# Spectral mixing and inverse transform of the second layer rewritten around packed tensor-engine tiles, with new weight, staging and output buffers

A Trainium2 kernel in Tile, reviewed for correctness before it was run.

## The reference

~~~python
import numpy as np
import jax
import jax.numpy as jnp
def _softmax(x, axis=-1):
    return jax.nn.softmax(x, axis=axis)
def _gelu(x):
    return jax.nn.gelu(x, approximate=True)
def _silu(x):
    return jax.nn.silu(x)
def _sigmoid(x):
    return jax.nn.sigmoid(x)
def _layernorm(x, axis=-1, eps=1e-5):
    m = jnp.mean(x, axis=axis, keepdims=True)
    v = jnp.var(x, axis=axis, keepdims=True)
    return (x - m) / jnp.sqrt(v + eps)
def _scatter_add(tgt, idx, src, axis=0):
    return tgt.at[idx].add(src)
def _segment_sum(src, seg, n):
    return jax.ops.segment_sum(src, seg, n)
kernel_name = 'mk_conv_preact_d2_conv_nchw64_e1c7c7'
def setup_inputs(seed: int = 0):
    np.random.seed(seed)
    _w = jnp.asarray
    def _rec_inputs():
        import jax
        import jax.numpy as jnp
        _gk = jax.random.key(seed)
        x = -0.0006537 + 1.001 * jax.random.normal(jax.random.fold_in(_gk, 1), (4, 64, 96, 96), jnp.float32)
        return x
    x = _rec_inputs()
    def _L0_conv_setup():
        import jax, jax.numpy as jnp
        import numpy as np
        key = jax.random.key(seed)
        ks = jax.random.split(key, 10)
        B, C, H, W = (4, 64, 96, 96)
        C8 = C // 8
        R = C // 16
        s = 0.05
        return {'x': jax.random.normal(ks[0], (B, C, H, W), dtype=jnp.float32), 'wq': jax.random.normal(ks[1], (C8, C), dtype=jnp.float32) * s, 'bq': jnp.zeros((C8,), dtype=jnp.float32), 'wk': jax.random.normal(ks[2], (C8, C), dtype=jnp.float32) * s, 'bk': jnp.zeros((C8,), dtype=jnp.float32), 'wv': jax.random.normal(ks[3], (C, C), dtype=jnp.float32) * s, 'bv': jnp.zeros((C,), dtype=jnp.float32), 'ca_w1': jax.random.normal(ks[4], (R, C), dtype=jnp.float32) * s, 'ca_w2': jax.random.normal(ks[5], (C, R), dtype=jnp.float32) * s}
    _L0_conv_all = _L0_conv_setup()
    _L0_conv_in = {k: v for k, v in _L0_conv_all.items() if k in ('wq', 'bq', 'wk', 'bk', 'wv', 'bv', 'ca_w1', 'ca_w2', )}
    del _L0_conv_all
    def _L1_conv_setup():
        import jax, jax.numpy as jnp
        import numpy as np
        key = jax.random.key(seed)
        ks = jax.random.split(key, 5)
        B, C_in, C_out, H, W, k = (16, 64, 64, 256, 256, 16)
        scale = 1.0 / (C_in * C_out)
        return {'u': jax.random.normal(ks[0], (B, C_in, H, W), dtype=jnp.float32), 'W_pos_re': scale * jax.random.normal(ks[1], (C_in, C_out, k, k), dtype=jnp.float32), 'W_pos_im': scale * jax.random.normal(ks[2], (C_in, C_out, k, k), dtype=jnp.float32), 'W_neg_re': scale * jax.random.normal(ks[3], (C_in, C_out, k, k), dtype=jnp.float32), 'W_neg_im': scale * jax.random.normal(ks[4], (C_in, C_out, k, k), dtype=jnp.float32)}
    _L1_conv_all = _L1_conv_setup()
    _L1_conv_in = {k: v for k, v in _L1_conv_all.items() if k in ('W_pos_re', 'W_pos_im', 'W_neg_re', 'W_neg_im', )}
    del _L1_conv_all
    return {
        "x": x,
        "L0_conv_wq": _L0_conv_in["wq"],
        "L0_conv_bq": _L0_conv_in["bq"],
        "L0_conv_wk": _L0_conv_in["wk"],
        "L0_conv_bk": _L0_conv_in["bk"],
        "L0_conv_wv": _L0_conv_in["wv"],
        "L0_conv_bv": _L0_conv_in["bv"],
        "L0_conv_ca_w1": _L0_conv_in["ca_w1"],
        "L0_conv_ca_w2": _L0_conv_in["ca_w2"],
        "L1_conv_W_pos_re": _L1_conv_in["W_pos_re"],
        "L1_conv_W_pos_im": _L1_conv_in["W_pos_im"],
        "L1_conv_W_neg_re": _L1_conv_in["W_neg_re"],
        "L1_conv_W_neg_im": _L1_conv_in["W_neg_im"],
    }
def reference(x, L0_conv_wq, L0_conv_bq, L0_conv_wk, L0_conv_bk, L0_conv_wv, L0_conv_bv, L0_conv_ca_w1, L0_conv_ca_w2, L1_conv_W_pos_re, L1_conv_W_pos_im, L1_conv_W_neg_re, L1_conv_W_neg_im):
    import jax
    import jax.numpy as jnp
    def _L0_conv_ref(x, wq, bq, wk, bk, wv, bv, ca_w1, ca_w2):
        import jax, jax.numpy as jnp
        import numpy as np
        B, C, H, W = x.shape
        N = H * W
        q = jnp.einsum('bchw,oc->bohw', x, wq) + bq[None, :, None, None]
        k = jnp.einsum('bchw,oc->bohw', x, wk) + bk[None, :, None, None]
        v = jnp.einsum('bchw,oc->bohw', x, wv) + bv[None, :, None, None]
        Q = q.reshape(B, -1, N)
        K = k.reshape(B, -1, N)
        V = v.reshape(B, C, N)
        energy = jnp.einsum('bcn,bcm->bnm', Q, K)
        att = jax.nn.sigmoid(energy)
        out = jnp.einsum('bcm,bnm->bcn', V, att).reshape(B, C, H, W)
        out = out + x
        avg = out.mean(axis=(2, 3))
        mx = out.max(axis=(2, 3))
        def mlp(f):
            h = jax.nn.relu(jnp.einsum('bc,rc->br', f, ca_w1))
            return jnp.einsum('br,cr->bc', h, ca_w2)
        scale = jax.nn.sigmoid(mlp(avg) + mlp(mx))
        return out * scale[:, :, None, None]
    def _L1_conv_ref(u, W_pos_re, W_pos_im, W_neg_re, W_neg_im):
        import jax, jax.numpy as jnp
        import numpy as np
        B, C_in, H, W = u.shape
        C_out = W_pos_re.shape[1]
        k = W_pos_re.shape[2]
        W_half = W // 2 + 1
        k_h = min(k, H // 2)
        k_w = min(k, W_half)
        R_pos = (W_pos_re + 1j * W_pos_im)[:, :, :k_h, :k_w]
        R_neg = (W_neg_re + 1j * W_neg_im)[:, :, :k_h, :k_w]
        u_hat = jnp.fft.rfft2(u, norm='ortho')
        top = jnp.einsum('bchw,cohw->bohw', u_hat[:, :, :k_h, :k_w], R_pos)
        bot = jnp.einsum('bchw,cohw->bohw', u_hat[:, :, H - k_h:, :k_w], R_neg)
        v_hat = jnp.zeros((B, C_out, H, W_half), dtype=u_hat.dtype)
        v_hat = v_hat.at[:, :, :k_h, :k_w].set(top)
        v_hat = v_hat.at[:, :, H - k_h:, :k_w].set(bot)
        return jnp.fft.irfft2(v_hat, s=(H, W), norm='ortho')
    def _gn(v, G=32, eps=1e-5):
        B_, C_, H_, W_ = v.shape
        g = v.reshape(B_, G, C_ // G, H_, W_)
        m = jnp.mean(g, axis=(2, 3, 4), keepdims=True)
        s = jnp.var(g, axis=(2, 3, 4), keepdims=True)
        return ((g - m) / jnp.sqrt(s + eps)).reshape(v.shape)
    def _ln_c(v, eps=1e-6):
        m = jnp.mean(v, axis=1, keepdims=True)
        s = jnp.var(v, axis=1, keepdims=True)
        return (v - m) / jnp.sqrt(s + eps)
    def _ln_t(v, eps=1e-5):
        m = jnp.mean(v, axis=-1, keepdims=True)
        s = jnp.var(v, axis=-1, keepdims=True)
        return (v - m) / jnp.sqrt(s + eps)
    def _to_tokens(v):
        B_, C_, H_, W_ = v.shape
        return v.reshape(B_, C_, H_ * W_).transpose(0, 2, 1)
    def _from_tokens(t, like):
        B_, C_, H_, W_ = like.shape
        return t.transpose(0, 2, 1).reshape(B_, C_, H_, W_)
    x = x + _L0_conv_ref(_gn(x), L0_conv_wq, L0_conv_bq, L0_conv_wk, L0_conv_bk, L0_conv_wv, L0_conv_bv, L0_conv_ca_w1, L0_conv_ca_w2)
    x = x + _L1_conv_ref(_gn(x), L1_conv_W_pos_re, L1_conv_W_pos_im, L1_conv_W_neg_re, L1_conv_W_neg_im)
    return x
~~~

## The kernel before

This version passed the check below.

~~~python
from contextlib import ExitStack
import concourse.bass as bass
import concourse.tile as tile
from concourse import mybir
from concourse.masks import make_identity
from concourse._compat import with_exitstack
F32 = mybir.dt.float32
F32R = mybir.dt.float32r
AF = mybir.ActivationFunctionType
ALU = mybir.AluOpType
AX = mybir.AxisListType
PSUM = bass.MemoryType.PSUM
P = 128
B, C, H, W = 4, 64, 96, 96
N = H * W
NPAIR = B // 2
C8 = C // 8
R = C // 16
KW = 16
KH = 32
NB = 512
NBLK = N // NB
NCH = N // P
BURST = 6
PART = 3
WKH = 2
GN_EPS = 1e-5
@with_exitstack
def tile_kernel(ctx: ExitStack, tc: tile.TileContext, x, wqT, bq, wkT, bk, wvT, bv,
                w1T, w2T, spec, fw, fh, gh, gw, pairavg, low, out):
    nc = tc.nc
    xf = x.rearrange("b c h w -> (b c) (h w)")
    outf = out.rearrange("b c h w -> (b c) (h w)")
    const = ctx.enter_context(tc.tile_pool(name="const", bufs=1))
    xpool = ctx.enter_context(tc.tile_pool(name="xpool", bufs=1))
    small = ctx.enter_context(tc.tile_pool(name="small", bufs=2))
    xs = []
    for p in range(NPAIR):
        xt = xpool.tile([P, N], F32, tag=f"x{p}", name=f"x{p}")
        for s in range(4):
            cols = bass.ts(s, N // 4)
            nc.sync.dma_start(xt[:, cols], xf[bass.ts(p, P), cols])
        xs.append(xt)
    ident = const.tile([P, P], F32, tag="ident", name="ident")
    make_identity(nc, ident)
    pav = const.tile([P, P], F32, tag="pav", name="pav")
    nc.scalar.dma_start(pav, pairavg)
    nhalf = const.tile([P, 1], F32, tag="nhalf", name="nhalf")
    nc.vector.memset(nhalf, -0.5)
    def rep_weights(wT, bias, name):
        wt = const.tile([P, P], F32, tag=name, name=name)
        bt = const.tile([P, 1], F32, tag=name + "b", name=name + "b")
        nc.vector.memset(wt, 0.0)
        nc.vector.memset(bt, 0.0)
        for r in range(4):
            b = r % 2
            for g in range(4):
                o = 32 * r + 8 * g
                nc.scalar.dma_start(wt[b * C:(b + 1) * C, o:o + C8], wT)
                nc.scalar.dma_start(bt[o:o + C8, :], bias)
        return wt, bt
    wq_sb, bq_sb = rep_weights(wqT, bq, "wq")
    wk_sb, bk_sb = rep_weights(wkT, bk, "wk")
    low_sb = const.tile([P, 2], F32, tag="low", name="low_sb")
    nc.scalar.dma_start(low_sb, low)
    wv_sb = const.tile([P, P], F32, tag="wv", name="wv")
    w1_sb = const.tile([P, 2 * R], F32, tag="w1", name="w1")
    w2_sb = const.tile([2 * R, P], F32, tag="w2", name="w2")
    bv_sb = const.tile([P, 2, C], F32, tag="bv", name="bv")
    nc.vector.memset(wv_sb, 0.0)
    nc.vector.memset(w1_sb, 0.0)
    nc.vector.memset(w2_sb, 0.0)
    for b in range(2):
        nc.scalar.dma_start(wv_sb[b * C:(b + 1) * C, b * C:(b + 1) * C], wvT)
        nc.scalar.dma_start(w1_sb[b * C:(b + 1) * C, b * R:(b + 1) * R], w1T)
        nc.scalar.dma_start(w2_sb[b * R:(b + 1) * R, b * C:(b + 1) * C], w2T)
        nc.scalar.dma_start(bv_sb[:, b, :], bv.to_broadcast([P, C]))
    fw_sb = const.tile([W, 3 * KW], F32, tag="fw", name="fw_sb")
    fh_sb = const.tile([H, 2, 3 * KH], F32, tag="fh", name="fh_sb")
    gh_sb = const.tile([2 * KH, H], F32, tag="gh", name="gh_sb")
    gw_sb = const.tile([2 * KW, W], F32, tag="gw", name="gw_sb")
    nc.scalar.dma_start(fw_sb, fw)
    nc.scalar.dma_start(fh_sb, fh)
    nc.scalar.dma_start(gh_sb, gh)
    nc.scalar.dma_start(gw_sb, gw)
    turn = [0]
    def evacuate(dst, src):
        turn[0] ^= 1
        if turn[0]:
            nc.vector.tensor_copy(dst, src)
        else:
            nc.scalar.copy(dst, src)
    def bn(stats, xt, s):
        nc.vector.bn_stats(stats[:, s, :], xt[:, bass.ts(s, NB)])
    def group_stats(stats, pool, tag, name):
        mv = small.tile([P, 2], F32, tag="mv", name=f"mv_{name}")
        nc.vector.bn_aggr(mv, stats.rearrange("p s k -> p (s k)"))
        pm = pool.tile([P, NB], F32, tag=tag, name=f"pm_{name}")
        nc.tensor.matmul(pm[:, 0:1], pav, mv[:, 0:1], start=True, stop=True)
        mr = small.tile([P, 2], F32, tag="mr", name=f"mr_{name}")
        nc.vector.tensor_copy(mr[:, 0:1], pm[:, 0:1])
        d = small.tile([P, 1], F32, tag="d", name=f"d_{name}")
        nc.vector.tensor_tensor(d, mv[:, 0:1], mr[:, 0:1], ALU.subtract)
        t = small.tile([P, 1], F32, tag="t", name=f"t_{name}")
        nc.vector.scalar_tensor_tensor(t, d, d, mv[:, 1:2], ALU.mult, ALU.add)
        pv = pool.tile([P, NB], F32, tag=tag, name=f"pv_{name}")
        nc.tensor.matmul(pv[:, 0:1], pav, t, start=True, stop=True)
        ve = small.tile([P, 1], F32, tag="ve", name=f"ve_{name}")
        nc.vector.tensor_scalar(ve, pv[:, 0:1], GN_EPS, None, ALU.add)
        nc.gpsimd.tensor_tensor(mr[:, 1:2], ve, nhalf, ALU.pow)
        return mr
    def normalize(dst, src, mr):
        nc.vector.tensor_scalar(dst, src, mr[:, 0:1], mr[:, 1:2], ALU.subtract, ALU.mult)
    stats1 = []
    with tc.tile_pool(name="xn", bufs=1) as xnp, \
            tc.tile_pool(name="kv", bufs=1) as kvp, \
            tc.tile_pool(name="q", bufs=2) as qp, \
            tc.tile_pool(name="att", bufs=2) as attp, \
            tc.tile_pool(name="ps_s", bufs=1, space=PSUM) as ps_s, \
            tc.tile_pool(name="ps_a", bufs=2, space=PSUM) as ps_a:
        eb = [ps_s.tile([P, PART, NB], F32, tag=f"e{i}", name=f"e{i}") for i in range(2)]
        def halves(src, bias, name):
            u = qp.tile([P, NB], F32, tag="full", name=f"full_{name}")
            h = qp.tile([P, NB], F32R, tag="high", name=f"high_{name}")
            nc.vector.tensor_scalar(u, src, bias, None, ALU.add)
            nc.vector.tensor_copy(h, u)
            return u, h
        def low_or_high(dst, u, h, is_low):
            nc.vector.scalar_tensor_tensor(dst, h.bitcast(F32), is_low, u, ALU.mult, ALU.add)
        for p in range(NPAIR):
            xt = xs[p]
            stats = small.tile([P, NBLK, 6], F32, tag="stats", name=f"stats0_{p}")
            for s in range(NBLK):
                bn(stats, xt, s)
            mr = group_stats(stats, ps_a, "a", f"l0_{p}")
            xn = xnp.tile([P, N], F32, tag="xn", name=f"xn_{p}")
            kT = kvp.tile([P, NCH // 2, P], F32R, tag="kT", name=f"kT_{p}")
            vT = kvp.tile([P, NCH, P], F32, tag="vT", name=f"vT_{p}")
            for s in range(NBLK):
                cols = bass.ts(s, NB)
                normalize(xn[:, cols], xt[:, cols], mr)
                pp = eb[s % 2]
                nc.tensor.matmul(pp[:, 0, :], wk_sb, xn[:, cols], start=True, stop=True)
                for i in range(4):
                    j = 4 * s + i
                    nc.tensor.matmul(pp[:, 1, bass.ts(i, P)], xn[:, bass.ts(j, P)], wv_sb,
                                     start=True, stop=True)
                ku, kh = halves(pp[:, 0, :], bk_sb, f"k_{p}_{s}")
                for e in range(2):
                    rows = slice(64 * e, 64 * e + 64)
                    of_e = [t[rows, :].rearrange("p (a e m) -> p a e m", e=2, m=P)[:, :, e, :]
                            for t in (ku, kh)]
                    low_or_high(kT[rows, 2 * s:2 * s + 2, :], *of_e, low_sb[rows, 1:2])
                nc.vector.tensor_tensor(
                    vT[:, 4 * s:4 * s + 4, :],
                    pp[:, 1, :].rearrange("p (i m) -> p i m", m=P),
                    bv_sb.rearrange("p b c -> p (b c)").unsqueeze(1).to_broadcast([P, 4, P]),
                    ALU.add)
            sums = small.tile([P, NBLK], F32, tag="sums", name=f"sums_{p}")
            maxs = small.tile([P, NBLK], F32, tag="maxs", name=f"maxs_{p}")
            def project_q(n):
                pq = ps_a.tile([P, NB], F32, tag="a", name=f"pq_{p}_{n}")
                nc.tensor.matmul(pq, wq_sb, xn[:, bass.ts(n, NB)], start=True, stop=True)
                qu, qh = halves(pq, bq_sb, f"q_{p}_{n}")
                q = qp.tile([P, NB], F32R, tag="q", name=f"q_{p}_{n}")
                low_or_high(q, qu, qh, low_sb[:, 0:1])
                return q
            def energies(n, g, q):
                for i in range(BURST):
                    t = BURST * g + i
                    r = 32 * (t % 4)
                    nc.tensor.matmul(eb[i // PART][:, i % PART, :], kT[r:r + 32, t // 4, :],
                                     q[r:r + 32, :], start=True, stop=True)
                at = attp.tile([P, BURST, NB], F32, tag="att", name=f"at_{p}_{n}_{g}")
                for h in range(BURST // PART):
                    nc.scalar.activation(at[:, bass.ts(h, PART), :], eb[h], AF.Sigmoid)
                return at
            def values(acc, g, at):
                for i in range(BURST):
                    j, b = (BURST * g + i) // 2, i % 2
                    half = slice(b * C, (b + 1) * C)
                    nc.tensor.matmul(acc[half, :], vT[:, j, half], at[:, i, :],
                                     start=(j == 0), stop=(j == NCH - 1))
            bursts = 2 * NCH // BURST
            q = project_q(0)
            at = energies(0, 0, q)
            for n in range(NBLK):
                acc = ps_a.tile([P, NB], F32, tag="a", name=f"acc_{p}_{n}")
                for g in range(bursts):
                    nxt = None
                    if g + 1 < bursts:
                        nxt = energies(n, g + 1, q)
                    elif n + 1 < NBLK:
                        q = qn
                        nxt = energies(n + 1, 0, q)
                    values(acc, g, at)
                    at = nxt
                    if g == bursts - 4 and n + 1 < NBLK:
                        qn = project_q(n + 1)
                blk = xn[:, bass.ts(n, NB)]
                nc.vector.scalar_tensor_tensor(blk, acc, 1.0, blk, ALU.mult, ALU.add,
                                               accum_out=sums[:, n:n + 1])
                nc.vector.tensor_reduce(maxs[:, n:n + 1], blk, AX.X, ALU.max)
            f = small.tile([P, 2], F32, tag="f", name=f"f_{p}")
            tot = small.tile([P, 1], F32, tag="tot", name=f"tot_{p}")
            nc.vector.tensor_reduce(tot, sums, AX.X, ALU.add)
            nc.vector.tensor_scalar(f[:, 0:1], tot, 1.0 / N, None, ALU.mult)
            nc.vector.tensor_reduce(f[:, 1:2], maxs, AX.X, ALU.max)
            ph = ps_a.tile([P, NB], F32, tag="a", name=f"ph_{p}")
            nc.tensor.matmul(ph[:2 * R, 0:2], w1_sb, f, start=True, stop=True)
            hid = small.tile([2 * R, 2], F32, tag="hid", name=f"hid_{p}")
            nc.vector.tensor_scalar(hid, ph[:2 * R, 0:2], 0.0, None, ALU.max)
            pg = ps_a.tile([P, NB], F32, tag="a", name=f"pg_{p}")
            nc.tensor.matmul(pg[:, 0:2], w2_sb, hid, start=True, stop=True)
            gsum = small.tile([P, 1], F32, tag="gsum", name=f"gsum_{p}")
            nc.vector.tensor_reduce(gsum, pg[:, 0:2], AX.X, ALU.add)
            gate = small.tile([P, 1], F32, tag="gate", name=f"gate_{p}")
            nc.scalar.activation(gate, gsum, AF.Sigmoid)
            stats = const.tile([P, NBLK, 6], F32, tag=f"stats1_{p}", name=f"stats1_{p}")
            for s in range(NBLK):
                cols = bass.ts(s, NB)
                nc.vector.scalar_tensor_tensor(xt[:, cols], xn[:, cols], gate, xt[:, cols],
                                               ALU.mult, ALU.add)
                bn(stats, xt, s)
            stats1.append(stats)
    with tc.tile_pool(name="big", bufs=1) as big, \
            tc.tile_pool(name="wspec", bufs=3) as wp, \
            tc.tile_pool(name="strip", bufs=3) as sp, \
            tc.tile_pool(name="ps1", bufs=8, space=PSUM) as ps:
        def bank(name):
            return ps.tile([P, NB], F32, tag="b", name=name)
        u = big.tile([P, KH, KW, 3, B], F32, tag="u", name="u")
        for p in range(NPAIR):
            mr = group_stats(stats1[p], ps, "b", f"l1_{p}")
            xT = big.tile([W, H, P], F32, tag="t48", name=f"xT_{p}")
            for g in range(H // 4):
                strip = sp.tile([P, 4, W], F32, tag="strip", name=f"strip_{p}_{g}")
                normalize(strip.rearrange("p h w -> p (h w)"),
                          xs[p][:, bass.ts(g, 4 * W)], mr)
                pt = bank(f"pt_{p}_{g}")
                for i in range(4):
                    nc.tensor.transpose(pt[:W, bass.ts(i, P)], strip[:, i, :], ident)
                evacuate(xT[:, 4 * g:4 * g + 4, :],
                         pt[:W, :].rearrange("w (h m) -> w h m", m=P))
            a = big.tile([H, 2, KW, 3, C], F32, tag="t24", name=f"a_{p}")
            for g in range(P // 8):
                pa = bank(f"pa_{p}_{g}")
                for i in range(8):
                    nc.tensor.matmul(pa[:H, bass.ts(i, 3 * KW)], xT[:, :, 8 * g + i], fw_sb,
                                     start=True, stop=True)
                b, c0 = 8 * g // C, 8 * g % C
                evacuate(a[:, b, :, :, c0:c0 + 8].rearrange("h k s c -> h c s k"),
                         pa[:H, :8 * 3 * KW].rearrange("h (c s k) -> h c s k", s=3, k=KW))
            for b in range(2):
                for g in range(KW // 4):
                    pu = bank(f"pu_{p}_{b}_{g}")
                    for i in range(4):
                        kw = 4 * g + i
                        o = pu[:, bass.ts(i, 3 * KH)]
                        nc.tensor.matmul(
                            o, a[:, b, kw, 1:3, :].rearrange("h s c -> h (s c)"),
                            fh_sb[:, 0, :], start=True, stop=False)
                        nc.tensor.matmul(
                            o, a[:, b, kw, 0:2, :].rearrange("h s c -> h (s c)"),
                            fh_sb[:, 1, :], start=False, stop=True)
                    evacuate(
                        u[:, :, 4 * g:4 * g + 4, :, 2 * p + b].rearrange("q h k s -> q k s h"),
                        pu[:, :4 * 3 * KH].rearrange("q (k s h) -> q k s h", s=3, h=KH))
        v = big.tile([C, B, KW, 3, KH], F32, tag="t24", name="v")
        for g in range(KH // WKH):
            wt = wp.tile([P, WKH, KW, C], F32, tag="wt", name=f"wt_{g}")
            nc.sync.dma_start(wt.rearrange("q h k o -> q (h k o)"), spec[g])
            for i in range(WKH):
                kh = WKH * g + i
                pv = bank(f"pv_{kh}")
                for kw in range(KW):
                    nc.tensor.matmul(pv[:C, bass.ts(kw, 3 * B)], wt[:, i, kw, :],
                                     u[:, kh, kw, :, :].rearrange("q s b -> q (s b)"),
                                     start=True, stop=True)
                evacuate(v[:, :, :, :, kh].rearrange("o b k s -> o k s b"),
                         pv[:C, :KW * 3 * B].rearrange("o (k s b) -> o k s b", s=3, b=B))
        for p in range(NPAIR):
            vt = big.tile([2 * KH, 2, 2, KW, C], F32, tag="u", name=f"vt_{p}")
            for b in range(2):
                for e in range(2):
                    for g in range(KW // 8):
                        pt = bank(f"pvt_{p}_{b}_{e}_{g}")
                        for i in range(8):
                            nc.tensor.transpose(
                                pt[:2 * KH, bass.ts(i, C)],
                                v[:, 2 * p + b, 8 * g + i, 1 - e:3 - e, :]
                                .rearrange("o s h -> o (s h)"),
                                ident[:C, :C])
                        evacuate(vt[:, b, e, 8 * g:8 * g + 8, :],
                                 pt[:2 * KH, :].rearrange("q (k o) -> q k o", o=C))
            z = big.tile([2 * KW, H, P], F32, tag="t48", name=f"z_{p}")
            for g in range(P // 4):
                pz = bank(f"pz_{p}_{g}")
                for i in range(4):
                    b, o = (4 * g + i) // C, (4 * g + i) % C
                    nc.tensor.matmul(pz[:2 * KW, bass.ts(i, H)],
                                     vt[:, b, :, :, o].rearrange("q e k -> q (e k)"), gh_sb,
                                     start=True, stop=True)
                evacuate(z[:, :, 4 * g:4 * g + 4].rearrange("q h m -> q m h"),
                         pz[:2 * KW, :4 * H].rearrange("q (m h) -> q m h", h=H))
            for g in range(H // 4):
                py = bank(f"py_{p}_{g}")
                for i in range(4):
                    nc.tensor.matmul(py[:, bass.ts(i, W)], z[:, 4 * g + i, :], gw_sb,
                                     start=True, stop=True)
                cols = bass.ts(g, 4 * W)
                nc.vector.tensor_tensor(xs[p][:, cols], py[:, :4 * W], xs[p][:, cols], ALU.add)
                if g % 4 == 3:
                    cols = bass.ts(g // 4, 16 * W)
                    nc.sync.dma_start(outf[bass.ts(p, P), cols], xs[p][:, cols])
def _constants():
    import numpy as np
    kh = np.r_[0:KH // 2, H - KH // 2:H]
    kw = np.arange(KW)
    tw = 2 * np.pi * ((np.arange(W)[:, None] * kw) % W) / W
    th = 2 * np.pi * ((np.arange(H)[:, None] * kh) % H) / H
    cw, sw, ch, sh = np.cos(tw), np.sin(tw), np.cos(th), np.sin(th)
    ortho = 1.0 / np.sqrt(H * W)
    fw = np.concatenate([-sw, cw, sw], 1) * ortho
    fh = np.stack([np.concatenate([-sh, ch, sh], 1), np.concatenate([ch, sh, -ch], 1)], 1)
    gh = np.concatenate([ch.T, sh.T], 0)
    twice = np.where(kw == 0, 1.0, 2.0)[:, None] * ortho
    gw = np.concatenate([twice * cw.T, -twice * sw.T], 0)
    pairavg = np.kron(np.eye(P // 2), np.full((2, 2), 0.5))
    row = np.arange(P)
    low = -np.stack([row // 8 % 2, row // 16 % 2], 1)
    named = {"fw": fw, "fh": fh, "gh": gh, "gw": gw, "pairavg": pairavg, "low": low}
    return {k: np.ascontiguousarray(a, dtype=np.float32) for k, a in named.items()}
def kernel(**inputs):
    import numpy as np
    import concourse.bacc as bacc
    from concourse.bass_utils import run_bass_kernel_spmd
    given = {k: np.asarray(a) for k, a in inputs.items()}
    l0 = {k[len("L0_conv_"):]: a for k, a in given.items() if k.startswith("L0_conv_")}
    rows = [np.stack([given[f"L1_conv_W_{s}_re"], given[f"L1_conv_W_{s}_im"]])
            .transpose(3, 0, 1, 4, 2) for s in ("pos", "neg")]
    spec = np.concatenate(rows).reshape(KH // WKH, WKH, P, KW, C).transpose(0, 2, 1, 3, 4)
    sent = {
        "x": given["x"],
        "wqT": l0["wq"].T, "bq": l0["bq"].reshape(C8, 1),
        "wkT": l0["wk"].T, "bk": l0["bk"].reshape(C8, 1),
        "wvT": l0["wv"].T, "bv": l0["bv"].reshape(1, C),
        "w1T": l0["ca_w1"].T, "w2T": l0["ca_w2"].T,
        "spec": spec.reshape(KH // WKH, P, WKH * KW * C),
        **_constants(),
    }
    nc = bacc.Bacc("TRN2", target_bir_lowering=False, num_devices=1)
    arrays, args = {}, []
    for name, a in sent.items():
        arrays[f"in_{name}_dram"] = np.ascontiguousarray(a)
        args.append(nc.dram_tensor(f"in_{name}_dram", a.shape, mybir.dt.from_np(a.dtype),
                                   kind="ExternalInput").ap())
    args.append(nc.dram_tensor("out_0_dram", (B, C, H, W), F32, kind="ExternalOutput").ap())
    with tile.TileContext(nc) as tc:
        tile_kernel(tc, *args)
    r = run_bass_kernel_spmd(nc, [arrays], core_ids=[0])
    return r.results[0]["out_0_dram"]
~~~

## The change

The change reworks the second layer from the spectral product to the stores. Each frequency row's product now uses the 12 columns of `u` as a 32-wide stationary operand, so four `kh` rows fill four column tiles of one PSUM bank and come out already transposed. Small DMAs then place the rows into one `vt` tile that covers both image pairs, which replaces the PE transposes. The inverse H and W transforms run as 64-row and 32-row tiles on replicated `gh_sb` and `gw_sb`, and the weight tiles get eight buffers so that loads run ahead.

~~~diff
--- before.py
+++ after.py
@@ -22,9 +22,9 @@
 NBLK = N // NB
 NCH = N // P
 BURST = 6
 PART = 3
-WKH = 2
+UPAD = 32 - 3 * B
 GN_EPS = 1e-5
 @with_exitstack
 def tile_kernel(ctx: ExitStack, tc: tile.TileContext, x, wqT, bq, wkT, bk, wvT, bv,
                 w1T, w2T, spec, fw, fh, gh, gw, pairavg, low, out):
@@ -76,14 +76,16 @@
         nc.scalar.dma_start(w2_sb[b * R:(b + 1) * R, b * C:(b + 1) * C], w2T)
         nc.scalar.dma_start(bv_sb[:, b, :], bv.to_broadcast([P, C]))
     fw_sb = const.tile([W, 3 * KW], F32, tag="fw", name="fw_sb")
     fh_sb = const.tile([H, 2, 3 * KH], F32, tag="fh", name="fh_sb")
-    gh_sb = const.tile([2 * KH, H], F32, tag="gh", name="gh_sb")
-    gw_sb = const.tile([2 * KW, W], F32, tag="gw", name="gw_sb")
+    gh_sb = const.tile([P, H], F32, tag="gh", name="gh_sb")
+    gw_sb = const.tile([P, W], F32, tag="gw", name="gw_sb")
     nc.scalar.dma_start(fw_sb, fw)
     nc.scalar.dma_start(fh_sb, fh)
-    nc.scalar.dma_start(gh_sb, gh)
-    nc.scalar.dma_start(gw_sb, gw)
+    for r in range(2):
+        nc.scalar.dma_start(gh_sb[bass.ts(r, 2 * KH), :], gh)
+    for r in range(4):
+        nc.scalar.dma_start(gw_sb[bass.ts(r, 2 * KW), :], gw)
     turn = [0]
     def evacuate(dst, src):
         turn[0] ^= 1
         if turn[0]:
@@ -223,14 +225,17 @@
                                                ALU.mult, ALU.add)
                 bn(stats, xt, s)
             stats1.append(stats)
     with tc.tile_pool(name="big", bufs=1) as big, \
-            tc.tile_pool(name="wspec", bufs=3) as wp, \
+            tc.tile_pool(name="wspec", bufs=8) as wp, \
             tc.tile_pool(name="strip", bufs=3) as sp, \
+            tc.tile_pool(name="vm", bufs=3) as vmp, \
             tc.tile_pool(name="ps1", bufs=8, space=PSUM) as ps:
         def bank(name):
             return ps.tile([P, NB], F32, tag="b", name=name)
-        u = big.tile([P, KH, KW, 3, B], F32, tag="u", name="u")
+        ut = big.tile([P, KH * KW * 3 * B + UPAD], F32, tag="u", name="u")
+        nc.vector.memset(ut[:, KH * KW * 3 * B:], 0.0)
+        u = ut[:, :KH * KW * 3 * B].rearrange("q (h k s b) -> q h k s b", k=KW, s=3, b=B)
         for p in range(NPAIR):
             mr = group_stats(stats1[p], ps, "b", f"l1_{p}")
             xT = big.tile([W, H, P], F32, tag="t48", name=f"xT_{p}")
             for g in range(H // 4):
@@ -265,55 +270,72 @@
                             fh_sb[:, 1, :], start=False, stop=True)
                     evacuate(
                         u[:, :, 4 * g:4 * g + 4, :, 2 * p + b].rearrange("q h k s -> q k s h"),
                         pu[:, :4 * 3 * KH].rearrange("q (k s h) -> q k s h", s=3, h=KH))
-        v = big.tile([C, B, KW, 3, KH], F32, tag="t24", name="v")
-        for g in range(KH // WKH):
-            wt = wp.tile([P, WKH, KW, C], F32, tag="wt", name=f"wt_{g}")
-            nc.sync.dma_start(wt.rearrange("q h k o -> q (h k o)"), spec[g])
-            for i in range(WKH):
-                kh = WKH * g + i
-                pv = bank(f"pv_{kh}")
-                for kw in range(KW):
-                    nc.tensor.matmul(pv[:C, bass.ts(kw, 3 * B)], wt[:, i, kw, :],
-                                     u[:, kh, kw, :, :].rearrange("q s b -> q (s b)"),
-                                     start=True, stop=True)
-                evacuate(v[:, :, :, :, kh].rearrange("o b k s -> o k s b"),
-                         pv[:C, :KW * 3 * B].rearrange("o (k s b) -> o k s b", s=3, b=B))
-        for p in range(NPAIR):
-            vt = big.tile([2 * KH, 2, 2, KW, C], F32, tag="u", name=f"vt_{p}")
-            for b in range(2):
-                for e in range(2):
-                    for g in range(KW // 8):
-                        pt = bank(f"pvt_{p}_{b}_{e}_{g}")
-                        for i in range(8):
-                            nc.tensor.transpose(
-                                pt[:2 * KH, bass.ts(i, C)],
-                                v[:, 2 * p + b, 8 * g + i, 1 - e:3 - e, :]
-                                .rearrange("o s h -> o (s h)"),
-                                ident[:C, :C])
-                        evacuate(vt[:, b, e, 8 * g:8 * g + 8, :],
-                                 pt[:2 * KH, :].rearrange("q (k o) -> q k o", o=C))
-            z = big.tile([2 * KW, H, P], F32, tag="t48", name=f"z_{p}")
-            for g in range(P // 4):
-                pz = bank(f"pz_{p}_{g}")
-                for i in range(4):
-                    b, o = (4 * g + i) // C, (4 * g + i) % C
-                    nc.tensor.matmul(pz[:2 * KW, bass.ts(i, H)],
-                                     vt[:, b, :, :, o].rearrange("q e k -> q (e k)"), gh_sb,
-                                     start=True, stop=True)
-                evacuate(z[:, :, 4 * g:4 * g + 4].rearrange("q h m -> q m h"),
-                         pz[:2 * KW, :4 * H].rearrange("q (m h) -> q m h", h=H))
-            for g in range(H // 4):
-                py = bank(f"py_{p}_{g}")
-                for i in range(4):
-                    nc.tensor.matmul(py[:, bass.ts(i, W)], z[:, 4 * g + i, :], gw_sb,
-                                     start=True, stop=True)
-                cols = bass.ts(g, 4 * W)
-                nc.vector.tensor_tensor(xs[p][:, cols], py[:, :4 * W], xs[p][:, cols], ALU.add)
-                if g % 4 == 3:
-                    cols = bass.ts(g // 4, 16 * W)
-                    nc.sync.dma_start(outf[bass.ts(p, P), cols], xs[p][:, cols])
+        vt = big.tile([P, 2, 2, KW, C], F32, tag="t24", name="vt")
+        queues = [nc.sync, nc.scalar, nc.gpsimd]
+        for q in range(KH // 4):
+            wts = []
+            for g in range(4):
+                wt = wp.tile([P, KW, C], F32, tag="wt", name=f"wt_{q}_{g}")
+                nc.sync.dma_start(wt.rearrange("q k o -> q (k o)"), spec[4 * q + g])
+                wts.append(wt)
+            vm = vmp.tile([P, KW, C], F32, tag="vm", name=f"vm_{q}")
+            for half in range(2):
+                pv = bank(f"pv_{q}_{half}")
+                for k in range(KW // 2):
+                    kw = half * (KW // 2) + k
+                    for g in range(4):
+                        at = ((4 * q + g) * KW + kw) * 3 * B
+                        nc.tensor.matmul(pv[bass.ts(g, 32), bass.ts(k, C)], ut[:, at:at + 32],
+                                         wts[g][:, kw, :], start=True, stop=True)
+                evacuate(vm[:, bass.ts(half, KW // 2), :],
+                         pv.rearrange("q (k o) -> q k o", o=C))
+            rows = vm.rearrange("(g r) k o -> g r (k o)", g=4)
+            for e in range(2):
+                for part in range(2):
+                    slot = ((1, 2), (0, 1))[e][part]
+                    for p in range(NPAIR):
+                        for b in range(2):
+                            to = 64 * p + 32 * part + 4 * q
+                            queues[(2 * e + part) % 2].dma_start(
+                                vt[to:to + 4, b, e, :, :].rearrange("q k o -> q (k o)"),
+                                rows[:, B * slot + 2 * p + b, :])
+        z = big.tile([P, H // 2, P], F32, tag="t48", name="z")
+        for m0 in range(0, P, 5):
+            n = min(5, P - m0)
+            pz = [bank(f"pz_{m0}_{p}") for p in range(NPAIR)]
+            for i in range(n):
+                b, o = divmod(m0 + i, C)
+                for p in range(NPAIR):
+                    rows = bass.ts(p, 2 * KH)
+                    nc.tensor.matmul(
+                        pz[p][rows, bass.ts(i, H)],
+                        vt[rows, b, :, :, o].rearrange("q e k -> q (e k)").unsqueeze(1)
+                        .to_broadcast([2 * KH, 2, 2 * KW]),
+                        gh_sb[rows, :], start=True, stop=True)
+            for p in range(NPAIR):
+                for half in range(2):
+                    rows = bass.ts(2 * p + half, 2 * KW)
+                    evacuate(z[rows, :, m0:m0 + n].rearrange("q h m -> q m h"),
+                             pz[p][rows, :n * H].rearrange("q (m h) -> q m h", h=H)
+                             [:, :, bass.ts(half, H // 2)])
+        HG = 4
+        for g in range(H // 2 // HG):
+            py = [bank(f"py_{g}_{r}") for r in range(4)]
+            for i in range(HG):
+                for r in range(4):
+                    rows = bass.ts(r, 2 * KW)
+                    nc.tensor.matmul(py[r][:, bass.ts(i, W)], z[rows, HG * g + i, :],
+                                     gw_sb[rows, :], start=True, stop=True)
+            for r in range(4):
+                p, first = r // 2, r % 2 * (H // 2)
+                cols = bass.ds((first + HG * g) * W, HG * W)
+                nc.vector.tensor_tensor(xs[p][:, cols], py[r][:, :HG * W], xs[p][:, cols],
+                                        ALU.add)
+                if g % 3 == 2:
+                    cols = bass.ds((first + HG * (g - 2)) * W, 3 * HG * W)
+                    queues[r % 2].dma_start(outf[bass.ts(p, P), cols], xs[p][:, cols])
 def _constants():
     import numpy as np
     kh = np.r_[0:KH // 2, H - KH // 2:H]
     kw = np.arange(KW)
@@ -338,16 +360,16 @@
     given = {k: np.asarray(a) for k, a in inputs.items()}
     l0 = {k[len("L0_conv_"):]: a for k, a in given.items() if k.startswith("L0_conv_")}
     rows = [np.stack([given[f"L1_conv_W_{s}_re"], given[f"L1_conv_W_{s}_im"]])
             .transpose(3, 0, 1, 4, 2) for s in ("pos", "neg")]
-    spec = np.concatenate(rows).reshape(KH // WKH, WKH, P, KW, C).transpose(0, 2, 1, 3, 4)
+    spec = np.concatenate(rows)
     sent = {
         "x": given["x"],
         "wqT": l0["wq"].T, "bq": l0["bq"].reshape(C8, 1),
         "wkT": l0["wk"].T, "bk": l0["bk"].reshape(C8, 1),
         "wvT": l0["wv"].T, "bv": l0["bv"].reshape(1, C),
         "w1T": l0["ca_w1"].T, "w2T": l0["ca_w2"].T,
-        "spec": spec.reshape(KH // WKH, P, WKH * KW * C),
+        "spec": spec.reshape(KH, P, KW * C),
         **_constants(),
     }
     nc = bacc.Bacc("TRN2", target_bir_lowering=False, num_devices=1)
     arrays, args = {}, []
~~~

## The check

The check is the build for the chip, then a run in the instruction-level simulator with its race detector on. The run must end, and the outputs must be finite and agree with the reference within bounds. The ways it can end:

A. it passes
B. a data race: two accesses to the same memory (SBUF, PSUM or DRAM) that nothing orders, a PSUM bank conflict among them
C. a semaphore race: a wait that different increments can meet, or an increment or clear that is not ordered with a wait and can change what the wait sees
D. deadlock or hang: instructions wait on each other for ever, whether the build finds the cycle, the simulator stops, or the run times out
E. NaN or inf turns up in an output or on the way
F. wrong values: finite, but they differ from the reference by more than the check allows
G. a read of memory that was never written or still holds another tile's data, or an access out of bounds
H. the build refuses the kernel: no space, an operand or instruction that the hardware rules do not allow, or a check of the builder such as low-precision accumulation
I. the chip stops the program with an error

## The review, before the run

**SBUF space (least trusted).** The pools of the last phase are all open together, over `const`, `xpool` and `small`. In bytes per partition:

- `xpool`: two tiles of 9216 fp32, 73,728.
- `big`: `ut` is 6164 × 4 = 24,656. Tag `t48` is still sized by `xT` `[W, H, P]` at 49,152, although `z` needs only half. Tag `t24` is still sized by `a` at 24,576. Sum 98,384.
- `wspec`: `wt` `[P, KW, C]` is 4,096, and `bufs=8` makes 32,768. Before it was 3 × 8,192 = 24,576.
- `vm`: 3 × 4,096 = 12,288, all new.
- `strip`: 3 × 1,536 = 4,608.

These come to 221,776 bytes, or 216.6 KiB. `const` adds about 6.2 KiB and `small` about 1.9 KiB with 32-byte padding, giving roughly 224.7 KiB. The Trainium skill's page "SBUF — State Buffer" gives 224 KiB active per partition on trn2 and about 208 KiB usable after the DMA-descriptor scratch. The total is about 16.7 KiB over the usable figure and, with padding, a few hundred bytes over the full 224 KiB.

The old version supports this count. Its attention phase needs 202,752 + about 8,300 bytes, or 206 KiB. Its spectral phase needs 201,216 + about 8,300 bytes, or 204.6 KiB. Both sit just under 208 KiB. The change adds 8 KiB to `wspec` and 12 KiB for `vm`, and shrinks no tag. The attention pools are closed by then, but their space is already counted as reusable; `xs` stays live until the final add. Nothing frees 17 KiB.

**Other builder rules.** The `pz` matmul passes a stationary operand `.unsqueeze(1).to_broadcast([2 * KH, 2, 2 * KW])`, three dims with a zero step. M = 64 matches the 64 output partitions, but the old code never used this form. The DMA source `rows[:, B * slot + 2 * p + b, :]` steps 32 partitions in dim 0, which is the leading dim and so a legal place for a partition step.

**PSUM.** `pv` takes column tiles at 0/32/64/96 and eight 64-wide slices, filling 512 columns. Every `pv`, `pz` and `py` matmul is start-and-stop, so a cleared flag cannot lose a partial sum. `pz` uses 5 × 96 = 480 columns in a separate bank per pair, and `py` uses 384 columns in four banks. Row tiles that may overlap write different banks. Eight slots suffice.

**Uninitialised reads.** The last slice of `ut` starts at 511 × 12 = 6132 and ends at 6164, exactly the tile's end; the 20 pad columns are zeroed. Other overhang reads the next `kw` columns, which are written. Rows 12–31 of each quadrant in `vm` are finite and never copied out.

**Layout.** `((1, 2), (0, 1))[e][part]` matches the old slice `1 - e:3 - e`. Row `64p + 32part + 4q + g` equals `kh = 4q + g` inside each pair, as `gh` expects. `spec` becomes `[KH, P, KW*C]` in the same order. `z` rows `32(2p + half)` meet the four copies of `gw`. For `m0 = 125`, `n` is 3 and all 128 columns are covered.

**Ordering and slots.** Tile tracks the `vm` DMAs against slot reuse. `vt` waits for the readers of `a_1`, and `z` waits for `xT_1`; neither closes a cycle. Four `wt` tiles per trip fit eight slots.

**Output.** Twelve trips with a store every third cover 48 rows for each `r`. The stores are disjoint and follow their adds.

**Numerics.** Everything in the changed part stays fp32, with the same sums.

Chances: A 0.06, B 0.01, C 0.005, D 0.01, E 0.005, F 0.02, G 0.01, H 0.875, I 0.005.

Forecast: H

## The result

The version was refused by the build.

~~~text
AssertionError: matmul: the stationary operand (lhsT) lowers to [[4096, 64], [0, 2], [64, 32]], which must be a [K, M] pattern with exactly one free dimension (got 3 dims including the partition dim); slice or rearrange lhsT so its free dims merge (the compiler back end: "RHS AP can only have one free dimension")
  line 382, in kernel: tile_kernel(tc, *args)
  line 311, in tile_kernel: nc.tensor.matmul(
~~~

## The repair

A later version passed the same check. Against the failing version:

~~~diff
--- before.py
+++ after.py
@@ -226,9 +226,9 @@
                 bn(stats, xt, s)
             stats1.append(stats)
     with tc.tile_pool(name="big", bufs=1) as big, \
-            tc.tile_pool(name="wspec", bufs=8) as wp, \
-            tc.tile_pool(name="strip", bufs=3) as sp, \
-            tc.tile_pool(name="vm", bufs=3) as vmp, \
+            tc.tile_pool(name="wspec", bufs=5) as wp, \
+            tc.tile_pool(name="strip", bufs=2) as sp, \
+            tc.tile_pool(name="vm", bufs=2) as vmp, \
             tc.tile_pool(name="ps1", bufs=8, space=PSUM) as ps:
         def bank(name):
             return ps.tile([P, NB], F32, tag="b", name=name)
@@ -300,25 +300,24 @@
                             queues[(2 * e + part) % 2].dma_start(
                                 vt[to:to + 4, b, e, :, :].rearrange("q k o -> q (k o)"),
                                 rows[:, B * slot + 2 * p + b, :])
-        z = big.tile([P, H // 2, P], F32, tag="t48", name="z")
-        for m0 in range(0, P, 5):
-            n = min(5, P - m0)
+        HH = H // 2
+        z = big.tile([P, HH, P], F32, tag="t48", name="z")
+        for m0 in range(0, P, 10):
+            n = min(10, P - m0)
             pz = [bank(f"pz_{m0}_{p}") for p in range(NPAIR)]
             for i in range(n):
                 b, o = divmod(m0 + i, C)
-                for p in range(NPAIR):
-                    rows = bass.ts(p, 2 * KH)
-                    nc.tensor.matmul(
-                        pz[p][rows, bass.ts(i, H)],
-                        vt[rows, b, :, :, o].rearrange("q e k -> q (e k)").unsqueeze(1)
-                        .to_broadcast([2 * KH, 2, 2 * KW]),
-                        gh_sb[rows, :], start=True, stop=True)
+                for half in range(2):
+                    for p in range(NPAIR):
+                        rows = bass.ts(p, 2 * KH)
+                        nc.tensor.matmul(
+                            pz[p][bass.ts(2 * p + half, 2 * KW), bass.ts(i, HH)],
+                            vt[rows, b, :, :, o].rearrange("q e k -> q (e k)"),
+                            gh_sb[rows, bass.ts(half, HH)], start=True, stop=True)
             for p in range(NPAIR):
-                for half in range(2):
-                    rows = bass.ts(2 * p + half, 2 * KW)
-                    evacuate(z[rows, :, m0:m0 + n].rearrange("q h m -> q m h"),
-                             pz[p][rows, :n * H].rearrange("q (m h) -> q m h", h=H)
-                             [:, :, bass.ts(half, H // 2)])
+                rows = bass.ts(p, 4 * KW)
+                evacuate(z[rows, :, m0:m0 + n].rearrange("q h m -> q m h"),
+                         pz[p][rows, :n * HH].rearrange("q (m h) -> q m h", h=HH))
         HG = 4
         for g in range(H // 2 // HG):
             py = [bank(f"py_{g}_{r}") for r in range(4)]
~~~

## Which parts matter

Each of these was run through the same check:

- only the part of the repair at lines 229 to 231 (from `tc.tile_pool(name="wspec", bufs=8) as wp, \`) of the failing version: was refused by the build, as before
- only the part of the repair at lines 303 to 305 (from `z = big.tile([P, H // 2, P], F32, tag="t48", name="z")`) of the failing version: was refused by the build, as before
- the repair without its part at lines 229 to 231 (from `tc.tile_pool(name="wspec", bufs=8) as wp, \`) of the failing version: was refused by the build ("ValueError: Not enough space for pool "wspec" with 32 kb per partition, max_allocated=0 in MemoryType.SB. There was 31.65625 kb per partition left /   Pool allocated at kernel.py:229 /   line 381, in kernel: tile_kernel(tc, *args)")
- the repair without its part at lines 309 to 321 (from `for p in range(NPAIR):`) of the failing version: was refused by the build, as before

## Why

The failing version holds two faults that the build refuses. The printed message belongs to the first one reached.

**The stationary operand.** Line 311 is the `pz` matmul. Its lhsT is `vt[rows, b, :, :, o].rearrange("q e k -> q (e k)").unsqueeze(1)` followed by `.to_broadcast([2 * KH, 2, 2 * KW])`. The tile `vt` is `[P, 2, 2, KW, C]`, so a partition row is 2 × 2 × 16 × 64 = 4096 elements. For fixed `b` and `o`, `k` steps by 64 and `e` steps by 16 × 64 = 1024. Those two merge into `[64, 32]`.

The broadcast puts `[0, 2]` in front. Merging it would need an outer step of 32 × 64 = 2048, and the step is 0. So the operand lowers to `[[4096, 64], [0, 2], [64, 32]]`, as the message prints, with two free dims where one is allowed. The pattern has this form on every trip, so no choice of `m0`, `i` or `p` avoids it.

The broadcast was there to obtain two copies of the 32 `(e k)` rows, on two 32-partition strips. Each strip then kept one half of the `H` columns.

**The space.** With the matmul repaired and the buffer counts left at 8, 3 and 3, the build says `Not enough space for pool "wspec" with 32 kb per partition` and `There was 31.65625 kb per partition left`. `wt` is 16 × 64 × 4 = 4 KiB, times 8 is 32 KiB. The pools `strip` (4.5 KiB) and `vm` (12 KiB) still had to follow, so the excess is 48.5 − 31.656, about 16.8 KiB. The matmul was refused while the kernel body was being traced. Since that version also had `bufs=8`, the space refusal must come later.

**The repair.** The part at lines 309 to 321 cures the first fault. It issues one matmul per `half`, with the plain 32-column lhsT, output partitions `bass.ts(2 * p + half, 2 * KW)` and moving operand `gh_sb[rows, bass.ts(half, HH)]`. Each strip now computes only the half it keeps, so the same values reach `z`. Without this part the build refused the kernel as before.

The part at lines 229 to 231 cures the second fault: 5 × 4 + 2 × 1.5 + 2 × 4 = 31 KiB, under 31.656. Alone it leaves the first refusal; without it the space error appears. Both parts are therefore necessary, and neither merely silences a check.

The part at lines 303 to 305 alone changes nothing in the refusal. It defines `HH`, which the new matmul lines use, and doubles the last-axis columns of `z` handled per trip, so that a bank still holds 480 columns (10 × 48, as 5 × 96 before). Keeping steps of 5 should also be legal (not run). The full repair leaves `ut`, the `pv` tiles, the `vt` DMAs, the `py` loop and the stores as they were, and it passed, so they are not at fault.

**Not settled.** No run cuts only some of the three pools. By the arithmetic, restoring any one of them to its count in the failing version exceeds 31.656 KiB (not run).

## On a chip

For the operand, the message attributes the rule to the compiler back end, so the kernel would not be built for a chip; nothing shown says what silicon would do with two free dims in a stationary operand. The space shortage is real on trn2: the Trainium skill's page "SBUF — State Buffer" gives about 208 KiB usable per partition, and the pools need about 16.8 KiB more than is left.

## The review in hindsight

The letter was right, and the fault that carried the forecast is real. The count of "about 16.7 KiB over the usable figure" agrees with the later run, which had 31.65625 KiB left for 48.5 KiB of pools.

It was not the first refusal, however. The review came to the operand that was refused first and left it open: "three dims with a zero step. M = 64 matches the 64 output partitions, but the old code never used this form." Matching M settles the output size only; it does not say whether a stationary operand may have two free dims.

The code offered a warning. Every lhsT in the earlier version merges to one free dim, for example `a[:, b, kw, 1:3, :].rearrange("h s c -> h (s c)")`. Here the steps 0 and 64 with count 32 cannot merge. Working that out could have made this operand a second ground for H rather than a side remark, although none of the skill pages states the rule of one free dim.

## What to carry to other kernels

When a matmul operand gains a broadcast or an extra dim, write its pattern as step and count pairs and see whether the free dims merge; outside `perf_mode=DoubleRow`, a stationary operand must come down to a single one, and a zero step in front of a real one does not merge. When buffer counts rise or a pool is added, sum every pool open at that point, with each tag at its largest tile times its buffer count, against about 208 KiB per partition. One build error can hide another, so finish the count after the first suspicion is found.
